# A change to a kernel

A Trainium2 kernel in raw Bass. Each change is traced through the code before it is run; then its result is given, and at the end why.

## The inputs

From the reference program:

~~~python
kernel_name = 'mk_gnn_preln_d1_gnn_r32_3cd6ac'
~~~

The reference program's inputs, by name, type and shape:

~~~text
x: float32 [50000, 512]
src: int32 [25000]
dst: int32 [25000]
edge_attr_20: float32 [25000, 20]
edge_attr_3: float32 [25000, 3]
edge_weight: float32 [25000]
L0_gnn_W_in2f_s: float32 [128, 128]
L0_gnn_W_in2f_v: float32 [128, 128]
L0_gnn_Wf1: float32 [20, 128]
L0_gnn_bf1: float32 [128]
L0_gnn_Wf2: float32 [128, 768]
L0_gnn_bf2: float32 [768]
L0_gnn_W1_s: float32 [256, 128]
L0_gnn_W1_v: float32 [256, 128]
L0_gnn_W2_s: float32 [128, 128]
L0_gnn_W2_v: float32 [128, 128]
~~~

## The kernel

This version passes the check below. Parts that the changes do not touch are left out, as marked.

~~~python
import math
from contextlib import ExitStack
import concourse.bass as bass
from concourse import mybir
F32 = mybir.dt.float32
I32 = mybir.dt.int32
BF16 = mybir.dt.bfloat16
ALU = mybir.AluOpType
ACT = mybir.ActivationFunctionType
P = 128
N_NODES = 50000
N_EDGES = 25000
D = 512
C = 128
N_RBF = 20
EPS = 1e-5
LOG2 = math.log(2.0)
Y0 = 1.0 / math.sqrt(4.0 * math.pi)
Y1_SCALE = math.sqrt(3.0 / (4.0 * math.pi))
RANK_TILES = -(-N_EDGES // P)
CHUNK = 7
N_CHUNKS = RANK_TILES // CHUNK
UNROLL = 4
UNITS = (4, 3)
LAG = 4
DIGIT = 256
HIGHS = N_NODES // DIGIT + 1
ACT_HIGHS = (1, 3, 5)
HIGH_SLOTS = 3
PAD_KEY = HIGHS * DIGIT - 1
ATTR = 4 + N_RBF
REC = 32
W_NODE, W_SOURCE, W_WEIGHT, W_VEC, W_RBF = 0, 1, 2, 3, 6
GROUP = 4
REAL = P - 1
N_GROUPS = -(-N_EDGES // (GROUP * REAL))
SORTED = RANK_TILES * P
PAD_ROWS = 11
N_ROWS = 1 + SORTED + PAD_ROWS * P
SKIP = 65536.0
SLOTS = 4
assert RANK_TILES % CHUNK == 0 and N_CHUNKS % UNROLL == 0 and N_GROUPS % SLOTS == 2
assert N_ROWS > GROUP * REAL * (N_GROUPS + 2) + 1
COPY_CHUNKS = 100
COPY_FIRST = 22
COPY_PER_CHUNK = 3
def at_least(eng, sem, value):
    if not (isinstance(value, int) and value <= 0):
        eng.wait_ge(sem, value)
def wait_apart(eng, sem, value, passed):
    eng.wait_ge(sem, value)
    eng.sem_inc(passed, 1)
def gnn_kernel(nc, x, src_cols, src_rows, dst_cols, attrs, w_in_s, w_in_v, wf1, bf1, wf2, bf2,
               w1_s, w1_v, w2_s, w2_v, out):
    table = nc.dram_tensor("records_by_node", [N_ROWS, REC], F32, kind="Internal").ap()
    ctx = ExitStack()
    with ctx:
        def sb(name, shape, dt=F32):
            return ctx.enter_context(nc.sbuf_tensor(name, shape, dt))
        def sem(name):
            return ctx.enter_context(nc.semaphore(name))
        ident = sb("ident", [P, P])
        ones_m = sb("ones_m", [P, P])
        after = sb("after", [P, P])
        before = sb("before", [P, UNITS[0] * P])
# ... lines 66 to 73 left out
        def part(room, start, *dims, dt=F32):
            per = 2 if dt == BF16 else 1
            flat = room[:, start:start + math.prod(dims) // per]
            if dt != F32:
                flat = flat.bitcast(dt)
            if len(dims) == 1:
                return flat
            names = "abcd"[:len(dims)]
            return flat.rearrange(f"p ({' '.join(names)}) -> p {' '.join(names)}", **dict(zip(names, dims)))
        TILE_KEYS = CHUNK * P
# ... lines 84 to 111 left out
        w_t = sb("w_t", [P, 2, C])
        wf1_sb = sb("wf1_sb", [N_RBF, C])
        bf1_sb = sb("bf1_sb", [P, 1])
        bf2_sb = sb("bf2_sb", [P, 4])
# ... lines 116 to 133 left out
        gsum = sb("gsum", [P, 2, 3, GROUP, C])
        sel = sb("sel", [P, 2, GROUP, P])
        ft_sb = sb("ft_sb", [N_RBF, GROUP * P])
        fa = sb("fa", [P, 3, GROUP * P])
        fr = sb("fr", [P, GROUP * P])
# ... lines 139 to 147 left out
        psum = [ctx.enter_context(nc.psum_tensor(f"bank{i}", [P, 512], F32)) for i in range(8)]
        FB = psum[0:4]
        b_sq, b_z, b_seg, b_s = psum[4:8]
        counts_ps, off_ps, look_ps = psum[0], psum[1], psum[2:6]
        S = {}
        for n in """keys_in iotas consts digits_made dig_made onehots_free onehots_made counts_upper counts_split
# ... lines 154 to 157 left out
                    stats_made mv_made mean_made var_made h_made g_first g_part pre_made
                    keyb_ready ft_ready h1_ready t_ready j_ready w_ready sq_ready z_ready seg_ready st_ready s2_ready
                    ft_copied h1_read f_exp f_ln t_copied w_copied sq_copied s_copied st_read b_exp b_ln
                    sel_made sel_done sp_done prod_done y_made v_added ssp_done s_added zeroed pool_passed dve_passed carried carry_start f_abs b_abs ys_made hirow_made""".split():
            S[n] = sem(n)
        chunk_keys = [sem(f"chunk_keys{h}") for h in range(2)]
# ... lines 164 to 169 left out
        SORT_LOOPS = N_CHUNKS // UNROLL
        N_LOOPS = N_GROUPS // SLOTS
        def steps(eng, step, first):
            for s in range(first, SLOTS):
                step(s, s // SLOTS, s % SLOTS)
            with eng.Fori(1, N_LOOPS) as i:
                for k in range(SLOTS):
                    step(SLOTS * i + k, i, k)
            for s in range(SLOTS * N_LOOPS, N_GROUPS):
                step(s, N_LOOPS, s % SLOTS)
        def loads(i, k, ahead, per):
            return per * 16 * (i + (k + ahead) // SLOTS + 1)
        block = ctx.enter_context(nc.Block())
        @block.sync
        def _(sp):
# ... lines 185 to 189 left out
            sp.dma_start(wf2_raw[:], wf2[:, 0:4 * C]).then_inc(S["weights_in"], 16)
            sp.dma_start(wf1_sb[:], wf1).then_inc(S["weights_in"], 16)
            sp.dma_start(bf1_sb[:], bf1.rearrange("(c a) -> c a", a=1)).then_inc(S["weights_in"], 16)
            for v in range(2):
# ... lines 194 to 198 left out
            def load_keys(c, h):
                sp.dma_start(keyrow[:, h, :], rows[:, bass.ds(c * TILE_KEYS, TILE_KEYS)].to_broadcast([P, TILE_KEYS])).then_inc(chunk_keys[h], 16)
            def load_recs(c, hh):
                sp.dma_start(recs[:, hh, :, 2:2 + ATTR], attr[:, bass.ds(c * CHUNK, CHUNK), :]).then_inc(chunk_recs[hh], 16)
# ... lines 203 to 209 left out
            def copy(c):
                sp.dma_start(o5[bass.ds(c * per, per), :], x5[bass.ds(c * per, per), :]).then_inc(S["copied"], 16)
            for c in range(COPY_FIRST):
                copy(c)
            def next_chunk(c, i, hh):
                sp.wait_ge(S["same_made"], (c - 1) * CHUNK + 2)
                load_keys(c, hh % 2)
                if not isinstance(i, int):
                    sp.wait_ge(chunk_out[hh], i * (16 * CHUNK))
                    load_recs(c, hh)
                for n in range(COPY_PER_CHUNK):
                    copy(c * COPY_PER_CHUNK + (COPY_FIRST + n - 2 * COPY_PER_CHUNK))
# ... lines 222 to 234 left out
            def load_rec(g, slot):
                src = bass.AP(table.tensor, g * (GROUP * REAL * REC), [[REC, P], [REAL * REC, GROUP], [1, REC + 1]])
                sp.dma_start(rec[:, slot, :, :], src).then_inc(rec_in[slot], 16)
            for g in range(SLOTS):
                load_rec(g, g)
            with sp.Fori(0, N_LOOPS) as i:
                for k in range(SLOTS):
                    s = SLOTS * i + k
                    sp.wait_ge(S["sel_done"], s + 1)
                    sp.wait_ge(S["ft_ready"], s + 1)
                    sp.wait_ge(S["scale_made"], 2 * s + 2)
# ... lines 246 to 251 left out
        def _(g):
            pool = nc.gpsimd
            pool.iota(iota_f[:], [[1, DIGIT]], base=0, channel_multiplier=0, allow_small_or_imprecise_dtypes=True).then_inc(S["iotas"], 1)
            pool.iota(iota_p[:], [[P, 2]], base=0, channel_multiplier=1, allow_small_or_imprecise_dtypes=True).then_inc(S["iotas"], 1)
            pool.memset(ones_m[:], 1.0).then_inc(S["consts"], 1)
            pool.memset(recs[:], 0.0).then_inc(S["consts"], 1)
# ... lines 258 to 279 left out
            def rows(b, slot):
                g.wait_ge(S["s_added"], b + 1)
                g.wait_ge(S["copied"], 16 * COPY_CHUNKS)
                g.sem_inc(S["pool_passed"], 1)
                for j in range(GROUP):
                    pool.indirect_dma_start(out, bass.IndirectOffsetOnAxis(ap=scat_i[:, slot, j:j + 1], axis=0),
                                            xs[:, slot, j, :], None, bounds_check=last_node, oob_is_err=False).then_inc(rows_out[slot], 16)
            def step(s, i, k):
                q = (k + 3) % SLOTS
                n = s + 3
                if n < N_GROUPS + 1 if isinstance(n, int) else True:
                    g.wait_ge(rec_in[q], loads(i, k, 3, 1))
                    at_least(g, S["t_ready"], 5 * s)
# ... lines 293 to 329 left out
                if not isinstance(p, int) or p < N_GROUPS:
# ... lines 331 to 344 left out
                    if not isinstance(p, int) or p >= 0:
                        z = (k + 2) % SLOTS
                        at_least(g, S["sel_done"], s + 1)
                        pool.tensor_tensor(scale[:, k % 2, :], newt[:, 3, 0:4], rec[:, z, :, W_WEIGHT], ALU.mult).then_inc(S["scale_made"], 1)
                        wait_apart(g, S["scale_made"], 2 * p + 1, S["pool_passed"])
# ... lines 350 to 355 left out
        def _(a):
# ... lines 357 to 361 left out
            def highs(tiles, slots, hh, n, free=None):
                for m, (j, slot) in enumerate(zip(tiles, slots)):
                    a.wait_ge(S["high_made"], n + m + 1)
                    act(high_far[:, slot, :], iota_b[:, 0:HIGHS], ACT.Abs, bias=dig[:, hh, 3, j:j + 1]).then_inc(S["high_far_made"], 1)
                for m, (j, slot) in enumerate(zip(tiles, slots)):
                    if free is not None:
                        a.wait_ge(S["onehots_free"], free + j + 1)
                    a.wait_ge(S["high_far_made"], n + m + 1)
                    act(onehot[:, j, 0, 0:HIGHS], high_far[:, slot, :], ACT.Relu, scale=-1.0, bias=1.0).then_inc(S["high_made"], 1)
# ... lines 371 to 380 left out
                    (m_a, wraw[:, 2, :], mix * Y0), (m_b, wraw[:, 3, :], mix * Y1_SCALE / math.sqrt(3.0)),
                    (w2_sb, wraw[:, 6, :], root))):
                act(dst[:], src, ACT.Copy, scale=factor).then_inc(S["weights_made"], 1)
            for v in range(2):
                for b in range(2):
                    cols = wf2_raw[:, 2 * C * v:2 * C * (v + 1)].rearrange("p (c a) -> p a c", a=2)[:, b, :]
                    act(wf2_sb[:, 2 * v + b, :], cols, ACT.Copy).then_inc(S["weights_made"], 1)
            a.wait_ge(S["weights_u"], 1)
            act(u_c[:], b_z[:, 0:C], ACT.Copy, scale=mix * root * Y1_SCALE).then_inc(S["weights_made"], 1)
            act(u_d[:], b_z[:, C:2 * C], ACT.Copy, scale=mix * root * Y0).then_inc(S["weights_made"], 1)
            def upper_counts(c, e):
                a.wait_ge(S["counts_moved"], 2 * c + e + 1)
                a.wait_ge(S["looked_up"], c * CHUNK + (UNITS[0] - UNITS[1] if e == 0 else UNITS[0]))
                act(counts_sb[:, e, 0, :, :], counts_ps[:].rearrange("p (a b) -> p a b", a=2), ACT.Copy).then_inc(S["counts_upper"], 1)
            def chunks(i, first=False):
                for hh in range(UNROLL):
                    c = UNROLL * i + hh
                    h = hh % 2
                    n = N_CHUNKS * len(ACT_HIGHS) + c * CHUNK
                    a.wait_ge(S["dig_made"], N_CHUNKS + c + 1)
                    if not (first and hh == 0):
                        a.wait_ge(S["counts_moved"], 2 * c)
                    highs((0, 1), (0, 1), hh, n)
                    upper_counts(c, 0)
                    highs((2, 3), (2, 3), hh, n + 2)
                    a.wait_ge(S["hirow_made"], c + 1)
                    at_least(a, S["high_t_made"], c)
                    act(high_far_t[:], hirow, ACT.Abs, bias=minus_p[:]).then_inc(S["high_t_far"], 1)
                    if not (first and hh == 0):
                        a.wait_ge(S["counts_moved"], 2 * c + 1)
                    highs((4, 5), (0, 1), hh, n + 4)
                    a.wait_ge(S["high_t_far"], c + 1)
                    act(onehot_t[:, h, 0, :], high_far_t[:], ACT.Relu, scale=-1.0, bias=1.0).then_inc(S["high_t_made"], 1)
                    upper_counts(c, 1)
                    highs((6,), (2,), hh, n + 6)
            chunks(0, first=True)
            with a.Fori(1, SORT_LOOPS) as i:
                chunks(i)
            def t_copy(f, i):
                a.wait_ge(S["t_ready"], 5 * f + i + 1)
                at_least(a, S["j_ready"], 5 * f)
                act(h_t[:, i, :], FB[(3 + i) % 4][:], ACT.Copy).then_inc(S["t_copied"], 1)
            def w_copy(f, i):
                bank, bias = ((0, 0), (1, 2), (3, 1), (1, 3))[i]
                a.wait_ge(S["w_ready"], 4 * f + i + 1)
                at_least(a, S["prod_done"], 6 * f)
                act(w_sb[:, i, :], FB[bank][:], ACT.Identity, bias=bf2_sb[:, bias:bias + 1]).then_inc(S["w_copied"], 1)
            def sq_copy(b, k, j):
                a.wait_ge(S["sq_ready"], 4 * b + j + 1)
                act(y[:, k % 2, j, 0:C], b_sq[:, 0:C], ACT.Copy).then_inc(S["ys_made"], 1)
                act(zq[:, j % 2, :], b_sq[:, C:2 * C], ACT.Copy).then_inc(S["sq_copied"], 1)
            def s_copy(b, j):
                a.wait_ge(S["seg_ready"], 4 * b + j + 1)
                at_least(a, S["st_ready"], b)
                act(s_sb[:, j, :], b_seg[:, 0:C], ACT.Copy).then_inc(S["s_copied"], 1)
            def carry(t, par, j):
                a.wait_ge(S["v_added"], t + 1)
                a.wait_ge(S["y_made"], t + 2)
                a.wait_ge(S["ys_made"], t + 2)
                act(y[0:1, par, j, :], b_seg[0:1, :], ACT.Copy).then_inc(S["carried"], 1)
            def normalise(p, z, tiles):
                a.wait_ge(S["mean_made"], p + 1)
                for j in tiles:
                    act(xg[:, z, j, :], xg[:, z, j, :], ACT.Relu, bias=minus_mean[:, j:j + 1]).then_inc(S["h_made"], 1)
            def step(s, i, k):
                b, f, n = s, s + 1, s + 3
                prep, early = (not isinstance(s, int) or 0 <= s + 2 < N_GROUPS), (not isinstance(s, int) or s + 3 < N_GROUPS)
                z = (k + 2) % SLOTS
                known = isinstance(s, int)
                back, front, pre = (not known or s >= 0), (not known or 0 <= s + 1 < N_GROUPS), (not known or s + 2 < N_GROUPS)
                if front:
                    a.wait_ge(S["ft_ready"], f + 1)
                    at_least(a, S["h1_ready"], f)
                    act(ft_sb[:], FB[1][0:N_RBF, :], ACT.Copy).then_inc(S["ft_copied"], 1)
                if back:
                    sq_copy(b, k, 0)
                if prep:
                    normalise(s + 2, z, (2,))
                if back:
                    carry(4 * b - 1, k % 2, 0)
                if front:
                    a.wait_ge(S["h1_ready"], f + 1)
                    at_least(a, S["f_exp"], f)
                    act(fa[:, 0, :], FB[2][:], ACT.Abs, bias=bf1_sb[:]).then_inc(S["f_abs"], 1)
                if back:
                    sq_copy(b, k, 1)
                if front:
                    at_least(a, S["sp_done"], f)
                    act(fr[:], FB[2][:], ACT.Relu, bias=bf1_sb[:]).then_inc(S["h1_read"], 1)
                    a.wait_ge(S["f_abs"], f + 1)
                    at_least(a, S["f_ln"], f)
                    act(fa[:, 1, :], fa[:, 0, :], ACT.Exp, scale=-1.0).then_inc(S["f_exp"], 1)
                if back:
                    s_copy(b, 0)
                if front:
                    t_copy(f, 0)
                    a.wait_ge(S["f_exp"], f + 1)
                    act(fa[:, 2, :], fa[:, 1, :], ACT.Ln, bias=1.0).then_inc(S["f_ln"], 1)
                if back:
                    carry(4 * b, k % 2, 1)
                if front:
                    t_copy(f, 1)
                    t_copy(f, 2)
                if back:
                    sq_copy(b, k, 2)
                    s_copy(b, 1)
                if prep:
                    normalise(s + 2, z, (3,))
                if back:
                    carry(4 * b + 1, k % 2, 2)
                if front:
                    t_copy(f, 3)
                    t_copy(f, 4)
                if front:
                    w_copy(f, 0)
                if back:
                    sq_copy(b, k, 3)
                if pre:
                    at_least(a, S["var_made"], s + 3)
                    a.wait_ge(S["squares"], 3 * n + 3)
                    at_least(a, S["rsq_made"], 2 * n)
                    act(rsq[:, 0, :], var[:], ACT.Ln).then_inc(S["rsq_made"], 1)
                    a.wait_ge(S["rsq_made"], 2 * n + 1)
                    at_least(a, S["newton"], 4 * n)
                    act(rsq[:, 1, :], rsq[:, 0, :], ACT.Exp, scale=-0.5).then_inc(S["rsq_made"], 1)
                if front:
                    w_copy(f, 1)
                if back:
                    s_copy(b, 2)
                    carry(4 * b + 2, k % 2, 3)
                if front:
                    w_copy(f, 2)
                if back:
                    s_copy(b, 3)
                    a.wait_ge(S["st_ready"], b + 1)
                    at_least(a, S["b_exp"], b)
                    act(ba[:, 0, :], b_s[:], ACT.Abs).then_inc(S["b_abs"], 1)
                    at_least(a, S["ssp_done"], b)
                    act(br[:], b_s[:], ACT.Relu).then_inc(S["st_read"], 1)
                if front:
                    w_copy(f, 3)
                if back:
                    a.wait_ge(S["b_abs"], b + 1)
                    at_least(a, S["b_ln"], b)
                    act(ba[:, 1, :], ba[:, 0, :], ACT.Exp, scale=-1.0).then_inc(S["b_exp"], 1)
                    a.wait_ge(S["b_exp"], b + 1)
                    act(ba[:, 2, :], ba[:, 1, :], ACT.Ln, bias=1.0).then_inc(S["b_ln"], 1)
                if early:
                    normalise(s + 3, (k + 3) % SLOTS, (0, 1))
            a.wait_ge(S["zeroed"], 2)
            a.wait_ge(S["carry_start"], 1)
            steps(a, step, -3)
        @block.tensor
        def _(pe):
            mm, tr = nc.tensor.matmul, nc.tensor.transpose
            def add_counts(slot):
                for c in range(2):
                    rows = min(HIGHS - P * c, P)
                    m = mm(counts_ps[0:rows, DIGIT * c:DIGIT * (c + 1)], onehot[:, slot, 0, P * c:P * c + rows], onehot[:, slot, 1, :],
                           start=False, stop=False, skip_group_check=True)
                return m
            pe.wait_ge(S["consts"], 7)
            pe.sem_inc(S["onehots_free"], CHUNK)
            pe.sem_inc(S["looked_up"], UNITS[0])
            mm(counts_ps[:, 0:DIGIT], zeros_b[:, 0:P], zeros_b[:], start=True, stop=False, skip_group_check=True)
            mm(counts_ps[:, DIGIT:2 * DIGIT], zeros_b[:, 0:P], zeros_b[:], start=False, stop=False, skip_group_check=True)
            with pe.Fori(0, N_CHUNKS) as i:
                for k in range(CHUNK):
                    pe.wait_ge(S["onehots_made"], i * CHUNK + k + 1)
                    if k in ACT_HIGHS:
                        pe.wait_ge(S["high_made"], i * len(ACT_HIGHS) + ACT_HIGHS.index(k) + HIGH_SLOTS + 1)
                    add_counts(k).then_inc(S["onehots_free"], 1)
            pe.wait_ge(S["weights_in"], 16 * 13)
            tr(b_sq[:, 0:C], wraw[:, 4, :], ident[:])
            tr(b_sq[:, C:2 * C], wraw[:, 5, :], ident[:]).then_inc(S["weights_t"], 1)
            pe.wait_ge(S["weights_tc"], 1)
            mm(b_z[:, 0:C], w_t[:, 0, :], wraw[:, 7, :], start=True, stop=True)
            mm(b_z[:, C:2 * C], w_t[:, 1, :], wraw[:, 7, :], start=True, stop=True).then_inc(S["weights_u"], 1)
            pe.wait_ge(S["totals_made"], 1)
            mm(off_ps[:, 0:1], after[:], row_total[:, 0:1], start=True, stop=True)
            mm(off_ps[:, 1:2], after[:], row_total[:, 1:2], start=True, stop=False)
            mm(off_ps[:, 1:2], ones_m[:], row_total[:, 0:1], start=False, stop=True).then_inc(S["offsets_made"], 1)
            pe.wait_ge(S["base_made"], 1)
            mm(counts_ps[:], ident[:], base.rearrange("p a b -> p (a b)"), start=True, stop=False, skip_group_check=True).then_inc(S["counts_moved"], 1)
            with pe.Fori(0, SORT_LOOPS) as i:
                for hh in range(UNROLL):
                    for e, start in enumerate((0, UNITS[0])):
                        tiles = range(start, start + UNITS[e])
                        pe.wait_ge(S["counts_split"], 2 * (UNROLL * i + hh) + e + 1)
                        for j in tiles:
                            pe.wait_ge(S["onehots_made"], RANK_TILES + (UNROLL * i + hh) * CHUNK + j + 1)
                            pe.wait_ge(S["high_made"], N_CHUNKS * len(ACT_HIGHS) + (UNROLL * i + hh) * CHUNK + j + HIGH_SLOTS + 1)
                            m = add_counts(j)
                        m.then_inc(S["counts_moved"], 1)
                        if e == 0:
                            pe.wait_ge(S["onehot_t_made"], UNROLL * i + hh + 1)
                            pe.wait_ge(S["high_t_made"], UNROLL * i + hh + 1)
                        for j in tiles:
                            k = hh * CHUNK + j
                            pe.wait_ge(S["look_free"], i * (UNROLL * CHUNK) + k + 1)
                            for c in range(2):
                                for bits in range(2):
                                    m = mm(look_ps[k % 4][:, 0:DIGIT], onehot_t[:, hh % 2, c, j * P:(j + 1) * P], counts_sb[:, e, bits, c, :],
                                           start=(c == 0 and bits == 0), stop=(c == 1 and bits == 1))
                            m.then_inc(S["looked_up"], 1)
            tile = [slice(j * P, (j + 1) * P) for j in range(GROUP)]
            def scalars_out(b):
                pe.wait_ge(S["ssp_done"], b + 1)
                pe.wait_ge(S["st_read"], b + 1)
                for j in range(GROUP):
                    m = mm(b_s[:, tile[j]], ssp_t[:, tile[j]], w2_sb[:], start=True, stop=True)
                m.then_inc(S["s2_ready"], 1)
            def step(s, i, k):
                b, f = s, s + 1
                known = isinstance(s, int)
                back, front = (not known or s >= 0), (not known or 0 <= s + 1 < N_GROUPS)
                q = (k + 1) % SLOTS
                fp, bp = (k + 1) % 2, k % 2
                def t_item(n):
                    bank = FB[(3 + n) % 4]
                    for j in range(GROUP):
                        if n == 4:
                            src = gsum[:, fp, 2, j, :]
                        elif n == 0:
                            src = xg[:, q, j, 0:C]
                        else:
                            src = xg[:, q, j, C:D].rearrange("p (c i) -> p i c", i=3)[:, n - 1, :]
                        m = tr(bank[:, tile[j]], src, ident[:])
                    m.then_inc(S["t_ready"], 1)
                def w_item(n):
                    bank, col = ((0, 0), (1, 2), (3, 1), (1, 3))[n]
                    mm(FB[bank][:], wf2_sb[:, col, :], sp_t[:], start=True, stop=True).then_inc(S["w_ready"], 1)
                def j_item(bank, w, n):
                    mm(FB[bank][:], w[:], h_t[:, n, :], start=True, stop=True).then_inc(S["j_ready"], 1)
                def scalar_messages(j):
                    at_least(pe, S["sq_copied"], 4 * b + j)
                    mm(b_sq[:, 0:C], prod[:, bp, 0, tile[j]], m_a[:], start=True, stop=False)
                    mm(b_sq[:, 0:C], prod[:, bp, 2, tile[j]], m_b[:], start=False, stop=True)
                    mm(b_sq[:, C:2 * C], prod[:, bp, 1, tile[j]], u_c[:], start=True, stop=True).then_inc(S["sq_ready"], 1)
                def vector_messages(j):
                    at_least(pe, S["y_made"], 4 * b + j)
                    for c in range(3):
                        m = mm(b_z[:, c * C:(c + 1) * C], prod[:, bp, 3 + c, tile[j]], u_d[:], start=True, stop=True)
                    m.then_inc(S["z_ready"], 1)
                def segment(j):
                    pe.wait_ge(S["y_made"], 4 * b + j + 1)
                    pe.wait_ge(S["carried"], 4 * b + j + 1)
                    mm(b_seg[:], sel[:, bp, j, :], y[:, bp, j, :], start=True, stop=True).then_inc(S["seg_ready"], 1)
                if front:
                    pe.wait_ge(rec_in[q], loads(i, k, 1, 1))
                    at_least(pe, S["w_copied"], 4 * f)
                    for j in range(GROUP):
                        m = tr(FB[1][0:N_RBF, tile[j]], rec[:, q, j, W_RBF:W_RBF + N_RBF], ident[:])
                    m.then_inc(S["ft_ready"], 1)
                if not known or s >= 1:
                    scalars_out(b - 1)
                if front:
                    at_least(pe, S["prod_done"], 6 * f)
                    for j in range(GROUP):
                        m = tr(FB[0][:, tile[j]], rec[:, q, j, W_NODE:W_NODE + 1].to_broadcast([P, P]), ident[:])
                    m.then_inc(S["keyb_ready"], 1)
                if back:
                    pe.wait_ge(S["prod_done"], 6 * b + 6)
                    scalar_messages(0)
                    vector_messages(0)
                if front:
                    pe.wait_ge(S["ft_copied"], f + 1)
                    mm(FB[2][:], wf1_sb[:], ft_sb[:], start=True, stop=True).then_inc(S["h1_ready"], 1)
                if back:
                    scalar_messages(1)
                if front:
                    pe.wait_ge(S["pre_made"], 4 * f + 4)
                    t_item(0)
                if back:
                    vector_messages(1)
                    pe.wait_ge(S["sel_done"], b + 1)
                    segment(0)
                if front:
                    pe.wait_ge(S["sel_made"], 4 * f + 4)
                    t_item(1)
                    pe.wait_ge(S["ft_copied"], f + 1)
                    t_item(2)
                if back:
                    scalar_messages(2)
                    vector_messages(2)
                    segment(1)
                if front:
                    pe.wait_ge(S["h1_read"], f + 1)
                    t_item(3)
                    pe.wait_ge(S["t_copied"], 5 * f + 1)
                    t_item(4)
                    pe.wait_ge(S["sp_done"], f + 1)
                    pe.wait_ge(S["t_copied"], 5 * f + 2)
                    w_item(0)
                if back:
                    scalar_messages(3)
                    vector_messages(3)
                if front:
                    pe.wait_ge(S["t_copied"], 5 * f + 3)
                    w_item(1)
                if back:
                    segment(2)
                if front:
                    pe.wait_ge(S["t_copied"], 5 * f + 4)
                    j_item(2, w_a, 0)
                    pe.wait_ge(S["t_copied"], 5 * f + 5)
                    w_item(2)
                    pe.wait_ge(S["w_copied"], 4 * f + 1)
                    j_item(0, w_b, 4)
                if back:
                    segment(3)
                    pe.wait_ge(S["s_copied"], 4 * b + 4)
                    at_least(pe, S["s_added"], b)
                    for j in range(GROUP):
                        m = tr(b_s[:, tile[j]], s_sb[:, j, :], ident[:])
                    m.then_inc(S["st_ready"], 1)
                if front:
                    pe.wait_ge(S["w_copied"], 4 * f + 2)
                    w_item(3)
                    pe.wait_ge(S["prod_done"], 6 * f + 2)
                    j_item(2, w_b, 1)
                    pe.wait_ge(S["w_copied"], 4 * f + 3)
                    j_item(3, w_b, 2)
                    pe.wait_ge(S["prod_done"], 6 * f + 3)
                    j_item(0, w_b, 3)
            pe.wait_ge(S["weights_made"], 11)
            mm(b_seg[:, 0:DIGIT], zeros_b[:, 0:P], zeros_b[:], start=True, stop=True)
            mm(b_seg[:, DIGIT:2 * DIGIT], zeros_b[:, 0:P], zeros_b[:], start=True, stop=True).then_inc(S["carry_start"], 1)
            steps(pe, step, -1)
            scalars_out(N_GROUPS - 1)
        @block.vector
        def _(d):
            v = nc.vector
            d.sem_inc(S["look_free"], len(look_ps))
            d.sem_inc(S["same_made"], 2)
            d.wait_ge(S["keys_in"], 32)
            v.tensor_single_scalar(digit_i[:, 0, :], key_i[:], 8, ALU.arith_shift_right).then_inc(S["digits_made"], 1)
            v.tensor_single_scalar(digit_i[:, 1, :], key_i[:], DIGIT - 1, ALU.bitwise_and).then_inc(S["digits_made"], 1)
            d.wait_ge(S["iotas"], 2)
            v.tensor_copy(iota_b[:], iota_f[:]).then_inc(S["digits_made"], 1)
            v.tensor_copy(digits[:, 2, 0:RANK_TILES], key_i[:]).then_inc(S["digits_made"], 1)
            d.wait_ge(S["digits_made"], 4)
            v.tensor_copy(digits[:, 0:2, 0:RANK_TILES], digit_i[:]).then_inc(S["digits_made"], 1)
            v.tensor_scalar(minus_p[:], iota_p[:, 0:1], -1.0, None, ALU.mult).then_inc(S["digits_made"], 1)
            d.wait_ge(S["digits_made"], 5)
            v.tensor_scalar(digits[:, 3, 0:RANK_TILES], digits[:, 0, 0:RANK_TILES], -1.0, None, ALU.mult).then_inc(S["digits_made"], 1)
            d.wait_ge(S["digits_made"], 7)
            v.tensor_copy(digits[:, :, RANK_TILES:RANK_TILES + CHUNK], digits[:, :, 0:CHUNK]).then_inc(S["digits_made"], 1)
            v.tensor_copy(dig[:, 0, :, :], digits[:, :, 0:CHUNK]).then_inc(S["dig_made"], 1)
            d.wait_ge(S["digits_made"], 8)
            def next_digits(c, hh):
                v.tensor_copy(dig[:, (hh + 1) % UNROLL, :, :], digits[:, :, bass.ds((c + 1) * CHUNK, CHUNK)]).then_inc(S["dig_made"], 1)
            def onehots(hh, j, high):
                if high:
                    v.tensor_scalar(onehot[:, j, 0, 0:HIGHS], iota_b[:, 0:HIGHS], dig[:, hh, 0, j:j + 1], None, ALU.is_equal)
                v.tensor_scalar(onehot[:, j, 1, :], iota_b[:], dig[:, hh, 1, j:j + 1], None, ALU.is_equal).then_inc(S["onehots_made"], 1)
            with d.Fori(0, SORT_LOOPS) as i:
                for hh in range(UNROLL):
                    c = UNROLL * i + hh
                    next_digits(c, hh)
                    d.wait_ge(S["dig_made"], c + 1)
                    for j in range(CHUNK):
                        d.wait_ge(S["onehots_free"], c * CHUNK + j + 1)
                        onehots(hh, j, j not in ACT_HIGHS)
            d.wait_ge(S["onehots_free"], RANK_TILES + CHUNK)
            v.tensor_copy(count.rearrange("p a b -> p (a b)"), counts_ps[:]).then_inc(S["hist_step"], 1)
            d.wait_ge(S["hist_step"], 1)
            d.wait_ge(S["consts"], 7)
            for c in range(2):
                v.tensor_tensor_scan(upto[:, c, :], before[:, 0:DIGIT], count[:, c, :], 0.0, ALU.mult, ALU.add).then_inc(S["hist_step"], 1)
            d.wait_ge(S["hist_step"], 3)
            v.tensor_copy(row_total[:], upto[:, :, DIGIT - 1]).then_inc(S["totals_made"], 1)
            d.wait_ge(S["totals_made"], 1)
            v.tensor_tensor(upto, upto, count, ALU.subtract).then_inc(S["hist_step"], 1)
            d.wait_ge(S["offsets_made"], 1)
            v.tensor_scalar(row_base[:], off_ps[:, 0:2], 1.0, None, ALU.add).then_inc(S["hist_step"], 1)
            d.wait_ge(S["hist_step"], 5)
            for c in range(2):
                m = v.tensor_scalar(base[:, c, :], upto[:, c, :], row_base[:, c:c + 1], None, ALU.add)
            m.then_inc(S["base_made"], 1)
            def look(bank, slot, hh, j, t):
                d.wait_ge(S["looked_up"], t + 1 + UNITS[0])
                d.wait_ge(S["look_free"], t - 2 + len(look_ps) + 1)
                v.scalar_tensor_tensor(out=junk_look[:, slot, :], in0=iota_f[:], scalar=dig[:, hh, 1, j:j + 1],
                                       in1=look_ps[bank][:, 0:DIGIT], op0=ALU.is_equal, op1=ALU.mult,
                                       accum_out=looked[:, hh % 2, j:j + 1]).then_inc(S["look_free"], 1)
            def places(c, hh):
                h = hh % 2
                d.wait_ge(S["look_free"], (c + 1) * CHUNK + len(look_ps))
                v.tensor_tensor(place[:], looked[:, h, :], same[:, h, :], ALU.add).then_inc(S["place_summed"], 1)
                d.wait_ge(S["place_summed"], c + 1)
                v.tensor_copy(place_i[:, hh, :], place[:]).then_inc(S["places_made"], 1)
            def chunks(i, first=False):
                for hh in range(UNROLL):
# ... lines 775 to 786 left out
                    for j in range(CHUNK):
                        k = hh * CHUNK + j
                        t = c * CHUNK + j
                        e = int(j >= UNITS[0])
                        r = j - e * UNITS[0]
                        if r == 0 and not (first and hh == 0):
                            d.wait_ge(S["counts_moved"], 2 * c + e)
                        onehots(hh, j, False)
                        d.wait_ge(S["same_made"], t + 1)
                        v.scalar_tensor_tensor(out=junk_same[:, k % 2, 0:(r + 1) * P], in0=keyrow[:, h, (j - r) * P:(j + 1) * P], scalar=dig[:, hh, 2, j:j + 1],
                                               in1=before[:, (UNITS[0] - 1 - r) * P:UNITS[0] * P], op0=ALU.is_equal, op1=ALU.mult,
                                               accum_out=same[:, h, j:j + 1]).then_inc(S["same_made"], 1)
                        if not (first and k < LAG):
                            kk = (k - LAG) % (UNROLL * CHUNK)
                            look(kk % 4, kk % 2, kk // CHUNK, kk % CHUNK, t - LAG)
                        if r == 0:
                            d.wait_ge(S["counts_upper"], 2 * c + e + 1)
                            v.tensor_tensor(counts_sb[:, e, 1, :, :], counts_ps[:].rearrange("p (a b) -> p a b", a=2),
                                            counts_sb[:, e, 0, :, :], ALU.subtract).then_inc(S["counts_split"], 1)
                        if j == LAG - 1 and not (first and hh == 0):
                            places(c - 1, (hh - 1) % UNROLL)
            chunks(0, first=True)
            with d.Fori(1, SORT_LOOPS) as i:
                chunks(i)
            for k in range(UNROLL * CHUNK - LAG, UNROLL * CHUNK):
                look(k % 4, k % 2, k // CHUNK, k % CHUNK, RANK_TILES - UNROLL * CHUNK + k)
            places(N_CHUNKS - 1, UNROLL - 1)
            def add_scalars(b, slot):
                d.wait_ge(S["s2_ready"], b + 1)
                v.tensor_tensor(xs[:, slot, :, 0:C], b_s[:].rearrange("p (g c) -> p g c", g=GROUP), xs[:, slot, :, 0:C], ALU.add).then_inc(S["s_added"], 1)
            def step(s, i, k):
                b, f, p = s, s + 1, s + 2
                known = isinstance(s, int)
                back, front, pre = (not known or s >= 0), (not known or 0 <= s + 1 < N_GROUPS), (not known or 0 <= s + 2 < N_GROUPS)
                early = not known or s + 3 < N_GROUPS
                fp, bp = (k + 1) % 2, k % 2
                q, z = (k + 1) % SLOTS, (k + 2) % SLOTS
                hv = [xg[:, z, j, C:D].rearrange("p (c i) -> p i c", i=3) for j in range(GROUP)]
                def combine(j):
                    d.wait_ge(S["z_ready"], 4 * b + j + 1)
                    d.wait_ge(S["sq_copied"], 4 * b + j + 1)
                    for c in range(3):
                        m = v.scalar_tensor_tensor(out=y[:, bp, j, (c + 1) * C:(c + 2) * C], in0=zq[:, j % 2, :], scalar=unit[:, k, j, c:c + 1],
                                                   in1=b_z[:, c * C:(c + 1) * C], op0=ALU.mult, op1=ALU.add)
                    m.then_inc(S["y_made"], 1)
                def add_vectors(j):
                    if j == 0:
                        d.wait_ge(xs_in[k], loads(i, k, 0, GROUP))
                    d.wait_ge(S["s_copied"], 4 * b + j + 1)
                    xv = xs[:, k, j, C:D].rearrange("p (c i) -> p i c", i=3)
                    v.tensor_tensor(xv, b_seg[:, C:D].rearrange("p (i c) -> p i c", i=3), xv, ALU.add).then_inc(S["v_added"], 1)
                def product(n, bank, w):
                    v.tensor_tensor(prod[:, fp, n, :], FB[bank][:], w_sb[:, w, :], ALU.mult).then_inc(S["prod_done"], 1)
                def projected(c):
                    for j in range(GROUP):
                        if c == 2:
                            d.wait_ge(S["g_part"], 4 * p + j + 1)
                        v.scalar_tensor_tensor(out=gsum[:, bp, c, j, :], in0=hv[j][:, c, :], scalar=unit[:, z, j, c:c + 1],
                                               in1=gsum[:, bp, c - 1, j, :], op0=ALU.mult, op1=ALU.add).then_inc(S["pre_made"] if c == 2 else S["g_part"], 1)
                def statistics(tiles):
                    for j in tiles:
                        v.bn_stats(stats[:, j, :], xg[:, (k + 3) % SLOTS, j, :]).then_inc(S["stats_made"], 1)
                def next_product(n, bank, w):
                    d.wait_ge(S["j_ready"], 5 * f + (1, 1, 2, 3, 4, 5)[n])
                    if n < 4:
                        d.wait_ge(S["w_copied"], 4 * f + n + 1)
                    product(n, bank, w)
                def selection(tiles):
                    for j in tiles:
                        v.tensor_scalar(sel[:, fp, j, :], FB[0][:, j * P:(j + 1) * P], rec[:, q, j, W_NODE:W_NODE + 1],
                                        scale[:, fp, j:j + 1], ALU.is_equal, ALU.mult).then_inc(S["sel_made"], 1)
                if not known or s >= 1:
                    add_scalars(b - 1, (k - 1) % SLOTS)
                if front:
                    d.wait_ge(S["keyb_ready"], f + 1)
                    d.wait_ge(S["scale_made"], 2 * f + 2)
                    at_least(d, S["seg_ready"], 4 * (f - 1))
                    selection((0, 1))
                if back:
                    combine(0)
                if front:
                    selection((2, 3))
                    d.wait_ge(S["sel_made"], 4 * f + 4)
                    v.tensor_copy(sel[:, fp, :, 0:1], sel[:, fp, :, P - 1:P]).then_inc(S["sel_done"], 1)
                if pre:
                    d.wait_ge(S["mv_made"], 4 * p + 4)
                    d.wait_ge(S["newton"], 4 * (s + 3))
                    v.tensor_scalar(var[:, 0:4], mv[:, :, 1], EPS, None, ALU.add).then_inc(S["var_made"], 1)
                if back:
                    combine(1)
                    add_vectors(0)
                if front:
                    d.wait_ge(S["f_ln"], f + 1)
                    at_least(d, S["w_ready"], 4 * f)
                    v.scalar_tensor_tensor(out=sp_t[:], in0=fr[:], scalar=-LOG2, in1=fa[:, 2, :], op0=ALU.add, op1=ALU.add).then_inc(S["sp_done"], 1)
                if early:
                    d.wait_ge(xg_in[(k + 3) % SLOTS], loads(i, k, 3, GROUP))
                    at_least(d, S["mv_made"], 4 * (p + 1))
                    statistics((0, 1))
                if back:
                    combine(2)
                    add_vectors(1)
                if early:
                    statistics((2, 3))
                if pre:
                    d.wait_ge(S["unit_made"], p + 1)
                    at_least(d, S["t_ready"], 5 * (p - 1))
                    d.wait_ge(S["h_made"], 4 * p + 4)
                    v.tensor_tensor(gsum[:, bp, 0, :, :], xg[:, z, :, C:D].rearrange("p g (c i) -> p g i c", i=3)[:, :, 0, :],
                                    unit[:, z, :, 0:1].to_broadcast([P, GROUP, C]), ALU.mult).then_inc(S["g_first"], 1)
                if back:
                    combine(3)
                    add_vectors(2)
                if early:
                    at_least(d, S["var_made"], p + 1)
                    wait_apart(d, S["stats_made"], 4 * (p + 1) + 4, S["dve_passed"])
                    for j in range(GROUP):
                        v.bn_aggr(mv[:, j, :], stats[:, j, :]).then_inc(S["mv_made"], 1)
                if pre:
                    d.wait_ge(S["g_first"], p + 1)
                    projected(1)
                if early:
                    at_least(d, S["h_made"], 4 * (p + 1))
                    d.wait_ge(S["mv_made"], 4 * (p + 1) + 4)
                    v.tensor_scalar(minus_mean[:], mv[:, :, 0], -1.0, None, ALU.mult).then_inc(S["mean_made"], 1)
                if front:
                    at_least(d, S["z_ready"], 4 * (f - 1))
                    next_product(0, 2, 0)
                    next_product(1, 2, 1)
                    next_product(2, 0, 2)
                if back:
                    add_vectors(3)
                if pre:
                    projected(2)
                if front:
                    next_product(3, 2, 3)
                if back:
                    d.wait_ge(S["b_ln"], b + 1)
                    at_least(d, S["s2_ready"], b)
                    v.scalar_tensor_tensor(out=ssp_t[:], in0=br[:], scalar=-LOG2, in1=ba[:, 2, :], op0=ALU.add, op1=ALU.add).then_inc(S["ssp_done"], 1)
                if front:
                    next_product(4, 3, 3)
                    next_product(5, 0, 3)
            steps(d, step, -3)
            add_scalars(N_GROUPS - 1, (N_GROUPS - 1) % SLOTS)
_OUTS = [((N_NODES, D), "float32")]
def kernel(**inputs):
    import numpy as _np
    import concourse.bacc as _bacc
    from concourse import mybir as _mybir
    from concourse.bass_utils import run_bass_kernel_spmd as _run
    a = {k: _np.asarray(v) for k, v in inputs.items()}
    pad = RANK_TILES * P - N_EDGES
    src = _np.concatenate([a["src"].astype(_np.int32), _np.full(pad, PAD_KEY, _np.int32)]).reshape(P, RANK_TILES)
    dst = _np.concatenate([a["dst"].astype(_np.int32), _np.zeros(pad, _np.int32)]).reshape(P, RANK_TILES)
    attrs = _np.concatenate([a["edge_weight"][:, None], a["edge_attr_3"], a["edge_attr_20"]], axis=1)
    attrs = _np.concatenate([attrs, _np.ones((pad, ATTR), _np.float32)]).reshape(P, RANK_TILES * ATTR)
    given = {
# ... lines 945 to 949 left out
    for name, value in given.items():
        value = _np.ascontiguousarray(value)
        arrays[f"in_{name}_dram"] = value
        args.append(nc.dram_tensor(f"in_{name}_dram", value.shape, _mybir.dt.from_np(value.dtype), kind="ExternalInput").ap())
    for i, (shape, dtype) in enumerate(_OUTS):
        dt = _mybir.dt.from_np(_np.dtype(dtype))
        args.append(nc.dram_tensor(f"out_{i}_dram", shape, dt, kind="ExternalOutput").ap())
# ... lines 957 to 960 left out
~~~

## The check

Each version is built for the chip and then run in the instruction-level simulator with its race detector on. The run must end, and the outputs must be finite and agree with the reference within bounds. A version can fail by a data race, a semaphore race, a deadlock, NaN or inf, wrong values, a read of memory that it has not written, or a refusal by the build. The simulator fills memory that was never written with NaN and refuses most reads of bytes that still belong to an earlier tile. The race detector takes semaphore waits and drains, with what follows from them, as order. Queue order serves between TensorE's matmuls and transposes, except in the row-tile case below; on another engine it does not order a compute instruction's write after an earlier compute instruction's read, whatever the distance. It also counts as data races, when nothing orders them, two engines on one PSUM bank and 32-partition quadrant, reads included; two matmuls from different row tiles of one tiling mode into one bank and quadrant; and two Pool instructions in which different Q7 cores both read or both write the same 16 partitions, the cores being counted from each operand's start partition. A wait on an engine's compute instruction covers its earlier compute instructions. Most reads of SBUF or PSUM bytes last written under another tensor's name are refused, padding included.

## Change 1, to the kernel above

~~~diff
--- before.py
+++ after.py
@@ -452,30 +452,29 @@
                     a.wait_ge(S["ft_ready"], f + 1)
                     at_least(a, S["h1_ready"], f)
                     act(ft_sb[:], FB[1][0:N_RBF, :], ACT.Copy).then_inc(S["ft_copied"], 1)
-                if back:
-                    sq_copy(b, k, 0)
-                if prep:
-                    normalise(s + 2, z, (2,))
-                if back:
-                    carry(4 * b - 1, k % 2, 0)
                 if front:
                     a.wait_ge(S["h1_ready"], f + 1)
                     at_least(a, S["f_exp"], f)
                     act(fa[:, 0, :], FB[2][:], ACT.Abs, bias=bf1_sb[:]).then_inc(S["f_abs"], 1)
-                if back:
-                    sq_copy(b, k, 1)
-                if front:
                     at_least(a, S["sp_done"], f)
                     act(fr[:], FB[2][:], ACT.Relu, bias=bf1_sb[:]).then_inc(S["h1_read"], 1)
+                if back:
+                    sq_copy(b, k, 0)
+                if front:
                     a.wait_ge(S["f_abs"], f + 1)
                     at_least(a, S["f_ln"], f)
                     act(fa[:, 1, :], fa[:, 0, :], ACT.Exp, scale=-1.0).then_inc(S["f_exp"], 1)
                 if back:
-                    s_copy(b, 0)
-                if front:
-                    t_copy(f, 0)
+                    sq_copy(b, k, 1)
+                    carry(4 * b - 1, k % 2, 0)
+                if front:
                     a.wait_ge(S["f_exp"], f + 1)
                     act(fa[:, 2, :], fa[:, 1, :], ACT.Ln, bias=1.0).then_inc(S["f_ln"], 1)
+                    t_copy(f, 0)
+                if back:
+                    s_copy(b, 0)
+                if prep:
+                    normalise(s + 2, z, (2,))
                 if back:
                     carry(4 * b, k % 2, 1)
                 if front:
@@ -635,6 +634,9 @@
                 if not known or s >= 1:
                     scalars_out(b - 1)
                 if front:
+                    pe.wait_ge(S["ft_copied"], f + 1)
+                    at_least(pe, S["prod_done"], 6 * f - 2)
+                    mm(FB[2][:], wf1_sb[:], ft_sb[:], start=True, stop=True).then_inc(S["h1_ready"], 1)
                     at_least(pe, S["prod_done"], 6 * f)
                     for j in range(GROUP):
                         m = tr(FB[0][:, tile[j]], rec[:, q, j, W_NODE:W_NODE + 1].to_broadcast([P, P]), ident[:])
@@ -643,10 +645,6 @@
                     pe.wait_ge(S["prod_done"], 6 * b + 6)
                     scalar_messages(0)
                     vector_messages(0)
-                if front:
-                    pe.wait_ge(S["ft_copied"], f + 1)
-                    mm(FB[2][:], wf1_sb[:], ft_sb[:], start=True, stop=True).then_inc(S["h1_ready"], 1)
-                if back:
                     scalar_messages(1)
                 if front:
                     pe.wait_ge(S["pre_made"], 4 * f + 4)
@@ -685,10 +683,12 @@
                     j_item(2, w_a, 0)
                     pe.wait_ge(S["t_copied"], 5 * f + 5)
                     w_item(2)
+                if back:
+                    segment(3)
+                if front:
                     pe.wait_ge(S["w_copied"], 4 * f + 1)
                     j_item(0, w_b, 4)
                 if back:
-                    segment(3)
                     pe.wait_ge(S["s_copied"], 4 * b + 4)
                     at_least(pe, S["s_added"], b)
                     for j in range(GROUP):
@@ -861,13 +861,11 @@
                     d.wait_ge(S["keyb_ready"], f + 1)
                     d.wait_ge(S["scale_made"], 2 * f + 2)
                     at_least(d, S["seg_ready"], 4 * (f - 1))
-                    selection((0, 1))
-                if back:
-                    combine(0)
-                if front:
-                    selection((2, 3))
+                    selection(range(GROUP))
                     d.wait_ge(S["sel_made"], 4 * f + 4)
                     v.tensor_copy(sel[:, fp, :, 0:1], sel[:, fp, :, P - 1:P]).then_inc(S["sel_done"], 1)
+                if back:
+                    combine(0)
                 if pre:
                     d.wait_ge(S["mv_made"], 4 * p + 4)
                     d.wait_ge(S["newton"], 4 * (s + 3))
~~~

### Trace

1. The hunks.
 - ACT: Abs and Relu on `FB[2]` move ahead of `sq_copy(b,k,0)`; Exp ahead of `sq_copy` 1; `carry(4b-1)` after `sq_copy` 1; Ln ahead of `t_copy(f,0)`; `s_copy(b,0)` and `normalise` (2,) later. Buffers `fa`, `fr`, `zq`, `y`, `h_t`, `s_sb`, `xg`.
 - PE: the `h1_ready` matmul into `FB[2]` moves ahead of the key transposes and gains `prod_done >= 6f-2`.
 - PE: the old matmul place goes; `scalar_messages(1)` follows `vector_messages(0)`.
 - PE: `segment(3)` moves ahead of the `w_copied 4f+1` wait and `j_item(0, w_b, 4)`.
 - DVE: all four selections and the `sel` copy precede `combine(0)`.

2. Is `FB[2]` free for the early matmul? Its users in a group are h1, `t_item(3)`, `j_item(2,w_a,0)` (products 0 and 1) and `j_item(2,w_b,1)` (product 3). Product 3 is the fourth `prod_done` of group f-1, count 6(f-1)+4 = 6f-2. For f=5 that is 28: 24 from groups 0 to 3, plus four. The threshold is exact; products 4 and 5 read banks 3 and 0.

3. Group f=0 skips that wait (-2), and `FB[2]` is `psum[2]`, also `look_ps[0]`. Can a look still read it? PE first waits `rec_in[q]`. The scatter and its wait before the table load are left out. Printed lines put `places` behind `look_free`, and the old matmul at f=0 had this record wait too; nothing it relied on is removed, since `prod_done 6f` was skipped at zero and `ft_copied` moved along.

4. Do Abs and Relu keep their guards? They wait `h1_ready f+1`, `f_exp f`, `sp_done f`. `t_item(3)` waits `h1_read f+1`, which covers the earlier Abs. Exp waits `f_abs f+1` and `f_ln f`. Ln overwrites `fa[:,2]`, last read by `sp_t` of f-1; the Relu already waited `sp_done f`. These close.

5. `zq` has two slots. `sq_copy(b,0)` overwrites slot 0, last read by `combine(b-1,2)`: `vector_messages(3)` of b-1 waited `y_made 4(b-1)+3` on PE before this `sq_ready`. `sq_copy(b,1)` overwrites slot 1 of `combine(b-1,3)`: `scalar_messages(1)` is still behind `vector_messages(0)`, which waits `y_made 4b`. `b_sq` reuse waits `sq_copied 4b+1`, incremented after both ACT reads. No gap.

6. Does the early h1 block PE? It needs `ft_copied f+1`. ACT must finish step s-1, then see `ft_ready`, issued earlier by PE. The end of ACT's step s-1 needs `mean_made s+3`, made by DVE in step s-1 before its products, and `st_ready`, issued by PE in step s-1. `prod_done 6f-2` needs only `j_ready 5(f-1)+3` and the w copies, all from the previous step. No edge returns to h1.

7. Middle trip, b=4, f=5. PE: ft, scalars_out(3), h1, keyb, scalar 0, vector 0, then `sq_copied >= 17`. ACT has h1, so Abs and Relu run (`sp_done >= 5`, previous DVE step), and `sq_copy` 0 makes 17. DVE gets keyb, `scale_made >= 12` and `seg_ready >= 16`, selects four, then `combine(0)` gives `y_made` 17. ACT's `sq_copy` 1 needs `sq_ready` 18, which PE issues; `carry(15)` needs `v_added` 16, `y_made` 17, `ys_made` 17, all reached. PE does `t_item(0)` (`pre_made >= 24`, previous DVE step), vector 1, then `segment(0)` on `carried` 17. ACT: Ln, `t_copy` 0 (`t_ready` 26), `s_copy` 0 (`seg_ready` 17). DVE: `combine(1)`, `add_vectors(0)` on `s_copied` 17, giving `v_added` 17 for `carry(16)`. The chain moves.

8. Could `segment(3)` wait on something now behind it? It needs `carried 4b+4`, from `carry(4b+2)`. ACT reaches that through `w_copy` 0 and 1 (w_items 0 and 1 issued), rsq and `s_copy` 2. `v_added 4b+3` comes from `add_vectors(2)`, ahead of every DVE product, so it never needs `j_ready 5f+2`. Pool's part of rsq is left out; its printed waits name `t_ready 5s` and `sel_done s+1`, neither behind the moved item. `FB[0]` remains guarded by `w_copied 4f+1`; `b_seg` by `carried`.

9. DVE selections: `sel[:,fp]` was read by group f-2, covered by `seg_ready 4(f-1)`. `FB[0]` is rewritten by `t_item(1)` only after `sel_made 4f+4`. `combine(0)` keeps both waits. `normalise` (2,) still waits `mean_made`, and `minus_mean` is rewritten only after `h_made 4(p+1)`, so moving it later is harmless. DVE's `h_made 4p+4` follows `add_vectors(1)`, whose `s_copy` 1 precedes `normalise` (3,) on ACT.

10. Ends: at s=-1 only front parts run; at s=N_GROUPS-1 only back parts, with `carry` and `sq_copy` outside the front guards. Each printed semaphore touched has increments from one engine. TensorE's queue completes matmuls in program order, as the Trainium skill states, so `sq_ready` and `h1_ready` cover earlier writes.

11. No fault follows from the printed lines. The riskiest access is the early write of `FB[2]`, closed by `at_least(pe, S["prod_done"], 6 * f - 2)`. The forecast is a pass, with residual doubt over the omitted Pool lines.

Verdict before the run: it passes the check (chance of passing: 88 in 100).

### Result

The version passed the check.

## Why change 1 passed

A near version failed with a data race:

~~~text
PsumBankConflict: PSUM bank conflict (core 0): PE WRITE(bank2) and the earlier DVE READ(bank2) both use PSUM bank 2, partitions 0-31, and nothing orders them: the earlier instruction is DVE instruction #1250 and engine PE is only synchronized with DVE instructions through #1245.
Prior Instruction I-5950 : DVE TensorTensor wait:S[w_copied]>=4 out=[dt.float32@prod_room_set+1536:[[6144, 128], [1, 512]]] in=[dt.float32@bank2_set:[[512, 128], [1, 512]], dt.float32@w_sb_set+1536:[[2048, 128], [1, 512]]] op=AluOpType.mult  update:S[prod_done]++1
[cut]
~~~

From that version to this one:

~~~diff
--- before.py
+++ after.py
@@ -636,4 +636,5 @@
                 if front:
                     pe.wait_ge(S["ft_copied"], f + 1)
+                    at_least(pe, S["prod_done"], 6 * f - 2)
                     mm(FB[2][:], wf1_sb[:], ft_sb[:], start=True, stop=True).then_inc(S["h1_ready"], 1)
                     at_least(pe, S["prod_done"], 6 * f)
~~~

The early matmul into `FB[2]` is where the version could most easily have broken. The last reader of that bank in the previous group is `next_product(3, 2, 3)`, the fourth `prod_done` of that group, count 6f-2. Without the added line, PE's last wait on the products is `prod_done` 6(f-1)+3, one product short; the wait for `6 * f` comes only after the matmul.

The message fits f=1. The read is on bank2, `w_sb_set+1536` is w_sb index 3, `prod_room_set+1536` is product 3 of half 0, and the wait is `w_copied>=4`. PE is ordered only through #1245. The product belongs to group 0, made in DVE's step s=-1; there, with no `add_vectors(3)`, the third product is followed by the four instructions of `projected(2)`, so the fourth product is #1250. `at_least(pe, S["prod_done"], 6 * f - 2)` waits for 4 there.

From s=1 on, `scalars_out(b - 1)` waits for `ssp_done`, which DVE raises after that product, so that wait already orders the pair. At s=0 it is not called.

The rule, two engines on one PSUM bank and quadrant needing an order, is in the message, the check and the Trainium skill's PSUM page.

On a chip. No chip run of this version is shown, and a pass in the simulator leaves that open.

The trace in hindsight. The forecast was right, and step 2 decided it: 6f-2 is the fourth product, the last read of `FB[2]`. Its sample f=5 (28) is correct, but the line is decisive only at f=1; later `ssp_done` covers the read.

Step 6 is false in "needs only `j_ready 5(f-1)+3` and the w copies": DVE must first pass `add_vectors(3)`, which waits for `s_copied`, and `projected(2)`. Both belong to the previous step, so its conclusion stands.

Step 10 is false in "at s=-1 only front parts run": there s+2 is 1 and s+3 is 2, so the `prep`, `pre` and `early` parts run too.

Steps 3 and 8 rested partly on left-out lines; the pass settles those doubts for the simulator.

To carry over. When a matmul into a shared PSUM bank moves earlier past a wait, find the bank's last reader on another engine and count which wait still covers it, above all in the first step, where a guarded helper's wait is absent.
